# A change to a kernel

A Trainium2 kernel in Tile. Each change is traced through the code before it is run; then its result is given, and at the end why.

## The inputs

From the reference program:

~~~python
kernel_name = 'mk_seq_postln_d1_jaxref_r4_eff9ad'
_drawn_inputs = setup_inputs
def setup_inputs(seed: int=0):
    np.random.seed(seed)
    _w = jnp.asarray
    def _L0_attn_setup():
        import jax, jax.numpy as jnp
        import numpy as np
        import math
        def _alibi_slopes(n_heads):
            def pow2(n):
                start = 2 ** (-2 ** (-(math.log2(n) - 3)))
                return [start ** i for i in range(n)]
            if math.log2(n_heads).is_integer():
                slopes = pow2(n_heads)
            else:
                closest = 2 ** math.floor(math.log2(n_heads))
                slopes = pow2(closest) + _alibi_slopes(2 * closest).tolist()[0::2][:n_heads - closest]
            return np.asarray(slopes, dtype=np.float32)
        key = jax.random.key(seed)
        ks = jax.random.split(key, 4)
        B, L, D = (2, 512, 256)
        s = 1.0 / math.sqrt(D)
        return {'x': jax.random.normal(ks[0], (B, L, D), jnp.float32), 'Wqkv': jax.random.normal(ks[1], (D, 3 * D), jnp.float32) * s, 'bqkv': jnp.zeros((3 * D,), jnp.float32), 'Wout': jax.random.normal(ks[2], (D, D), jnp.float32) * s, 'bout': jnp.zeros((D,), jnp.float32)}
    _L0_attn_in = _L0_attn_setup()
    def _L0_ffn_setup():
        import math
        import jax, jax.numpy as jnp
        import numpy as np
        NUM_EXPERTS = 8
        TOP_K = 2
        CAPACITY_FACTOR = 1.0
        B, S, H, I = (4, 512, 256, 1024)
        key = jax.random.key(seed)
        k_x, k_rw, k_wi, k_wo = jax.random.split(key, 4)
        x = jax.random.normal(k_x, (B, S, H), dtype=jnp.float32)
        lim = math.sqrt(6.0 / (H + NUM_EXPERTS))
        router_w = jax.random.uniform(k_rw, (NUM_EXPERTS, H), minval=-lim, maxval=lim, dtype=jnp.float32)
        router_b = jnp.zeros((NUM_EXPERTS,), dtype=jnp.float32)
        experts_inter = jax.random.normal(k_wi, (NUM_EXPERTS - 1, H, I), dtype=jnp.float32) / math.sqrt(H)
        experts_out = jax.random.normal(k_wo, (NUM_EXPERTS - 1, I, H), dtype=jnp.float32) / math.sqrt(I)
        return {'x': x, 'router_w': router_w, 'router_b': router_b, 'experts_inter': experts_inter, 'experts_out': experts_out}
    _L0_ffn_in = _L0_ffn_setup()
    _d = {'L0_attn_x': _L0_attn_in['x'], 'L0_attn_Wqkv': _L0_attn_in['Wqkv'], 'L0_attn_bqkv': _L0_attn_in['bqkv'], 'L0_attn_Wout': _L0_attn_in['Wout'], 'L0_attn_bout': _L0_attn_in['bout'], 'L0_ffn_router_w': _L0_ffn_in['router_w'], 'L0_ffn_router_b': _L0_ffn_in['router_b'], 'L0_ffn_experts_inter': _L0_ffn_in['experts_inter'], 'L0_ffn_experts_out': _L0_ffn_in['experts_out']}
    _x0 = _d['L0_attn_x']
    _d['L0_attn_x'] = jax.random.normal(jax.random.fold_in(jax.random.key(seed), 1), (2, 2048, 256), dtype=_x0.dtype)
    del _x0
    return _d
def setup_inputs(seed=0):
    import zlib
    import numpy as np
    out = dict(_drawn_inputs(seed))
    spreads = {'L0_attn_bqkv': (0.0, 0.1), 'L0_attn_bout': (0.0, 0.1), 'L0_ffn_router_b': (0.0, 0.1)}
    factors = {}
    for name, (base, spread) in spreads.items():
        noise = np.random.default_rng([zlib.crc32(name.encode()), seed]).standard_normal(out[name].shape)
        drawn = base * np.exp(spread * noise) if base else spread * noise
        out[name] = jnp.asarray(drawn.astype(out[name].dtype))
    for name, factor in factors.items():
        out[name] = (out[name] * factor).astype(out[name].dtype)
    return out
~~~

## The kernel

This version passes the check below. Parts that the changes do not touch are left out, as marked.

~~~python
import math
from contextlib import ExitStack
import numpy as np
import concourse.bass as bass
import concourse.tile as tile
from concourse import mybir
from concourse._compat import with_exitstack
F32 = mybir.dt.float32
F32R = mybir.dt.float32r
I32 = mybir.dt.int32
U32 = mybir.dt.uint32
AF = mybir.ActivationFunctionType
ALU = mybir.AluOpType
AX = mybir.AxisListType
P = 128
B, L, D = 2, 2048, 256
H, HD = 16, 16
G = 4
HG = H // G
NT = B * L // P
TB = L // P
QB = 512
NQB = L // QB
NE, CAP, FF = 7, 512, 1024
NX = NE + 1
NSLOT = NE * CAP
NTOK = B * L
ROW = D + 2 * NX
EPS = 1e-5
SMALL_SCORE, SMALL_V, ZERO_EXP, SHIFT = 20.0, 1e6, 104.0, 40.0
NE_COLS, E_ZERO = 960, 416
def alibi_slopes():
    start = 2 ** (-(2 ** (-(math.log2(H) - 3))))
    return np.asarray([start**i for i in range(H)], dtype=np.float32)
def shape_constants():
# ... lines 36 to 41 left out
        inside, before, behind = (pos >= lo) & (pos < hi), pos < lo, pos >= hi
# ... lines 43 to 68 left out
    small = np.concatenate(
        [
# ... lines 71 to 75 left out
            np.tile(NX - np.arange(NX), (P, 1)),
            np.tile(CAP * np.arange(NX), (P, 1)),
            np.tile(np.arange(NX) < NE, (P, 1)),
            (NSLOT + p)[:, None],
            np.tile(NTOK * (np.arange(NX) < NE - 1), (P, 1)),
            P * np.arange(NT)[None, :] + p[:, None],
        ],
        axis=1,
    ).astype(np.float32)
    return {
        "c_q": np.tile(q1, (HG, 1)),
        "c_k": np.tile(k1, (HG, 1)),
# ... lines 88 to 97 left out
):
    nc = tc.nc
    slopes = alibi_slopes()
    const = ctx.enter_context(tc.tile_pool(name="const", bufs=1))
    small = ctx.enter_context(tc.tile_pool(name="small", bufs=2))
    ps_st = ctx.enter_context(tc.tile_pool(name="ps_st", bufs=3, space=bass.MemoryType.PSUM))
    ps_acc = ctx.enter_context(tc.tile_pool(name="ps_acc", bufs=2, space=bass.MemoryType.PSUM))
    dram = ctx.enter_context(tc.tile_pool(name="dram", bufs=1, space=bass.MemoryType.DRAM))
    xbuf = dram.tile([NSLOT + P, ROW], F32, name="xbuf")
    ybuf = dram.tile([2 * NTOK + P, D], F32, name="ybuf")
    zbuf = dram.tile([NTOK + P, D], F32, name="zbuf")
    qd = [[[dram.tile([8, 4, HD, QB], F32, name=f"qd_{b}_{m}_{i}") for i in range(NQB)] for m in range(2)] for b in range(B)]
    kd = [[[dram.tile([8, 4, HD, QB], F32, name=f"kd_{b}_{m}_{i}") for i in range(NQB)] for m in range(2)] for b in range(B)]
    vd = [[dram.tile([P, 4, D], F32, name=f"vd_{b}_{i}") for i in range(NQB)] for b in range(B)]
    def st_tile(name):
        return ps_st.tile([P, 2, QB], F32, tag="st", name=name)
    wqk_sb = const.tile([P, 2, 2, D], F32, name="wqk_sb")
    wv_sb = const.tile([P, 2, D], F32, name="wv_sb")
    wo_sb = const.tile([P, 2, D], F32, name="wo_sb")
    bqk_sb = const.tile([P, 2, 2], F32, name="bqk_sb")
    cs = const.tile([P, c_small.shape[1]], F32, name="cs")
    x_all = const.tile([P, NT, ROW], F32, name="x_all")
    p_rt = ctx.enter_context(tc.tile_pool(name="p_rt", bufs=2))
    p_xr = ctx.enter_context(tc.tile_pool(name="p_xr", bufs=1))
    pctx = ExitStack()
    p_x = pctx.enter_context(tc.tile_pool(name="p_x", bufs=2, side="right"))
    p_s = pctx.enter_context(tc.tile_pool(name="p_s", bufs=2, side="right"))
    p_s1 = pctx.enter_context(tc.tile_pool(name="p_s1", bufs=1, side="right"))
    actx = ExitStack()
    p_k = actx.enter_context(tc.tile_pool(name="p_k", bufs=3))
    p_q = actx.enter_context(tc.tile_pool(name="p_q", bufs=2))
    p_v = actx.enter_context(tc.tile_pool(name="p_v", bufs=2))
    p_e = actx.enter_context(tc.tile_pool(name="p_e", bufs=1))
    p_pr = actx.enter_context(tc.tile_pool(name="p_pr", bufs=6))
    p_t = actx.enter_context(tc.tile_pool(name="p_t", bufs=1))
    p_pair = actx.enter_context(tc.tile_pool(name="p_pair", bufs=4))
    def load_x(b, i):
        xb = p_x.tile([P, 2, QB], F32, tag="xb", name=f"xb_{b}_{i}")
        nc.sync.dma_start(out=xb, in_=xt[b].rearrange("(c p) l -> p c l", p=P)[:, :, i * QB : (i + 1) * QB])
        return xb
    for a, (w, bias) in enumerate(((wq, bq), (wk, bk))):
# ... lines 139 to 142 left out
    bv_sb = const.tile([P, D], F32, name="bv_sb")
    nc.scalar.dma_start(out=bv_sb, in_=bv.partition_broadcast(P))
    blk_f = p_s1.tile([P, P], F32, tag="vs", name="blk_f")
    nc.scalar.dma_start(out=blk_f, in_=c_blk)
    blk = const.tile([P, P], F32R, name="blk")
    nc.vector.tensor_copy(blk, blk_f)
    fk_sb = const.tile([P, 2, 12, H], F32, name="fk_sb")
    bo_sb = const.tile([P, D], F32, name="bo_sb")
    rb_sb = const.tile([P, NX], F32, name="rb_sb")
    rw_sb = const.tile([P, 2, NX], F32, name="rw_sb")
    fill = const.tile([P, 4, ROW], F32, name="fill")
    xv = x.rearrange("b (t p) d -> p (b t) d", p=P)
    def load_rest():
        nc.sync.dma_start(out=bo_sb, in_=bout.partition_broadcast(P))
        nc.sync.dma_start(out=wo_sb, in_=wo.rearrange("p (m e) -> p m e", m=2))
        nc.sync.dma_start(out=fk_sb, in_=c_fk)
        nc.sync.dma_start(out=cs, in_=c_small)
        nc.sync.dma_start(out=rb_sb, in_=rb.partition_broadcast(P))
        nc.sync.dma_start(out=rw_sb, in_=rw.rearrange("(c p) e -> p c e", p=P))
    def load_residual(i):
        xs = x_all[:, 4 * i : 4 * i + 4, 0:D]
        nc.sync.dma_start(out=xs, in_=xv[:, 4 * i : 4 * i + 4, :])
        nc.gpsimd.tensor_tensor(xs, xs, bo_sb.unsqueeze(1).to_broadcast([P, 4, D]), ALU.add)
    def clear_slots():
        for e in range(NE):
            nc.sync.dma_start(out=xbuf[e * CAP : (e + 1) * CAP, :].rearrange("(s p) d -> p s d", p=P), in_=fill)
    def make_fill():
        nc.gpsimd.memset(fill, 0.0)
        places = fill[:, :, D : D + NX].bitcast(U32)
        for e0, e1, spare_at in ((0, NE - 1, 2 * NTOK), (NE - 1, NX, NTOK)):
            nc.gpsimd.tensor_scalar(
                places[:, :, e0:e1],
                token[:, 0:1].unsqueeze(2).to_broadcast([P, 4, e1 - e0]),
                float(spare_at),
                None,
                ALU.add,
            )
    at = 0
    def part(n):
        nonlocal at
        at += n
        return cs[:, at - n : at]
    ident, ones, before = part(P), part(P), part(P)
    part(32 + G)
    rank, first_slot, computes, spare, second_at = part(NX), part(NX), part(NX), part(1), part(NX)
    token = part(NT)
    keep_w = const.tile([P, NT], F32, name="keep_w")
    base = const.tile([P, 5, NX], F32, name="base")
    bad = const.tile([1, 2], F32, name="bad")
    n2 = const.tile([P, B, 2, 2, NQB], F32, name="n2")
    vm = const.tile([P, B, NQB, 2], F32, name="vm")
    def rstd(var, n, name):
        ve = small.tile([P, n], F32, tag=f"ve{n}", name=f"ve_{name}")
        s0 = small.tile([P, n], F32, tag=f"s0{n}", name=f"s0_{name}")
        r0 = small.tile([P, n], F32, tag=f"r0{n}", name=f"r0_{name}")
        nc.vector.tensor_scalar(ve, var, EPS, None, ALU.add)
        nc.vector.tensor_scalar(s0.bitcast(I32), ve.bitcast(I32), 1, None, ALU.arith_shift_right)
        nc.vector.tensor_scalar(r0.bitcast(I32), s0.bitcast(I32), -1.0, float(0x5F3759DF), ALU.mult, ALU.add)
        for _ in range(3):
            nc.vector.tensor_mul(s0, r0, r0)
            nc.vector.tensor_mul(s0, s0, ve)
            nc.vector.tensor_scalar(s0, s0, -0.5, 1.5, ALU.mult, ALU.add)
            nc.vector.tensor_mul(r0, r0, s0)
        return r0
    def project_qk(b, m, i, xb):
        n0 = f"{b}_{m}_{i}"
        hi = p_s.tile([P, 2, QB], F32R, tag="hi", name=f"hi_{n0}")
        lo = p_s.tile([P, 2, QB], F32R, tag="lo", name=f"lo_{n0}")
        for a, dst in ((1, kd), (0, qd)):
# ... lines 212 to 223 left out
        sq = p_s1.tile([P, 2, QB], F32R, tag="sq", name=f"sq_{n0}")
# ... lines 225 to 227 left out
        ps = st_tile(f"nrm_{n0}")
# ... lines 229 to 231 left out
    def project_v(b, i, xb):
        vs = p_s1.tile([P, 4, D], F32, tag="vs", name=f"vs_{b}_{i}")
# ... lines 234 to 257 left out
    def project_all(b):
        for i in range(NQB):
            xb = load_x(b, i)
            yield 1
            for m in range(2):
                yield from project_qk(b, m, i, xb)
                yield 2
            yield from project_v(b, i, xb)
            yield 2
    def project_half(b, m):
        for i in range(NQB):
            xb = load_x(b, i)
            yield 1
            yield from project_qk(b, m, i, xb)
            yield 3
    def find_flag():
        mx = small.tile([P, B, 2, 2], F32, tag="mx", name="mx")
        pr = small.tile([P, B * 2], F32, tag="mxp", name="mxp")
        top = small.tile([P, 2], F32, tag="mxt", name="mxt")
        nc.vector.tensor_reduce(mx, n2, AX.X, ALU.max)
        nc.vector.tensor_tensor(
            pr.rearrange("p (b m) -> p b m", m=2), mx[:, :, :, 0], mx[:, :, :, 1], ALU.mult
        )
        nc.vector.tensor_reduce(top[:, 0:1], pr, AX.X, ALU.max)
        nc.vector.tensor_reduce(top[:, 1:2], vm.rearrange("p b i h -> p (b i h)"), AX.X, ALU.max)
        nc.vector.tensor_scalar(top[:, 0:1], top[:, 0:1], 0.99 / (4 * SMALL_SCORE) ** 2 / 0.98, None, ALU.mult)
        nc.vector.tensor_scalar(top[:, 1:2], top[:, 1:2], 1.0 / SMALL_V, None, ALU.mult)
        nc.vector.tensor_reduce(top[:, 0:1], top, AX.X, ALU.max)
        yield 4
        ps = st_tile("flag_t")
        nc.tensor.transpose(ps[0:1, 0, 0:P], top[:, 0:1], ident)
        one = small.tile([1, 1], F32, tag="one", name="one")
        nc.vector.tensor_reduce(one, ps[0:1, 0, 0:P], AX.X, ALU.max)
        nc.vector.tensor_scalar(bad[:, 0:1], one, 1.0, None, ALU.is_gt)
    def reach(g, hp):
        return int((2 * SMALL_SCORE + ZERO_EXP) / slopes[4 * g + 2 * hp + 1]) + 1
# ... lines 294 to 314 left out
        after = []
# ... lines 316 to 323 left out
        made, fill = [[]], 0
# ... lines 325 to 340 left out
    def later(gen, wait=0):
        waiting.append([step + wait, gen])
    def pump():
        for w in waiting:
            if w[0] <= step:
                try:
                    wait = next(w[1])
                except StopIteration:
                    waiting.remove(w)
                    return
                if wait is not None:
                    w[0] = step + wait
                    return
    def finish(gen):
        for w in [w for w in waiting if w[1] is gen]:
            waiting.remove(w)
        for _ in gen:
            pass
    def project_out(b, m, n, at_t):
        ps = st_tile(f"o_{b}_{m}_{n}").rearrange("p a (u e) -> p (a u) e", e=D)
        for u in range(4):
            nc.tensor.matmul(ps[:, u, :], at_t[:, u * P : (u + 1) * P], wo_sb[:, m, :], start=True, stop=True)
        xs = x_all[:, b * TB + 4 * n : b * TB + 4 * n + 4, 0:D]
        nc.vector.tensor_tensor(xs, ps, xs, ALU.add)
        if m == 1:
            yield from route(b, n)
        yield 0
    def unit_tiles(b, g):
        ks = [p_k.tile([P, L], F32R, tag="k", name=f"k_{b}_{g}_{hp}") for hp in range(2)]
        return ks, p_v.tile([P, TB, HG * HD], F32, tag="vu", name=f"vu_{b}_{g}")
    def load_keys(b, g, i, ks):
        for hp in range(2):
            h0 = 4 * (g % 2) + 2 * hp
            nc.sync.dma_start(
                out=ks[hp][:, i * QB : (i + 1) * QB].bitcast(F32),
                in_=kd[b][g // 2][i][h0 : h0 + 2].rearrange("h r d c -> (h r d) c"),
            )
    def load_values(b, g, i, vu):
        nc.sync.dma_start(
            out=vu[:, 4 * i : 4 * i + 4, :], in_=vd[b][i][:, :, g * HG * HD : (g + 1) * HG * HD]
        )
    def load_unit(b, g):
        ks, vu = unit_tiles(b, g)
        for i in range(NQB):
            load_keys(b, g, i, ks)
        for i in range(NQB):
            load_values(b, g, i, vu)
        return ks, vu
    def load_tables(b, g):
        e = p_e.tile([P, HG, NE_COLS], F32, tag="e", name=f"e_{b}_{g}")
        nc.sync.dma_start(out=e, in_=c_e[HG * g : HG * g + HG].rearrange("h p x -> p h x"))
        f = None
        if g:
            f = p_e.tile([P, 2, QB], F32, tag="f", name=f"f_{b}_{g}")
            nc.sync.dma_start(out=f, in_=c_fq[g])
        return e, f
    def load_q(b, g, n):
        q = p_q.tile([P, 2, QB], F32R, tag="q", name=f"q_{b}_{g}_{n}")
        for hp in range(2):
            h0 = 4 * (g % 2) + 2 * hp
            nc.sync.dma_start(
                out=q[:, hp, :].bitcast(F32), in_=qd[b][g // 2][n][h0 : h0 + 2].rearrange("h r d c -> (h r d) c")
            )
        return q
    def values(b, g, n, vu):
        va = p_v.tile([P, TB, HG, 32], F32, tag="va", name=f"va_{b}_{g}_{n}")
# ... lines 407 to 416 left out
        for t0, t1, f in parts:
# ... lines 418 to 449 left out
    def block(b, g, n, ks, va, e_t, f_t, q_t):
        n0 = f"{b}_{g}_{n}"
# ... lines 452 to 459 left out
        accs, sums = {}, []
        def acc(kind):
            if kind not in accs:
                accs[kind] = ps_acc.tile([P, QB], F32, tag="acc", name=f"acc_{n0}_{kind}")
            return accs[kind]
        def done(kind):
            a = accs.pop(kind)
            if kind in "BA":
                w = p_t.tile([P, QB], F32, tag=f"w{kind}", name=f"w{kind}_{n0}")
# ... lines 469 to 477 left out
            turned = p_t.tile([P, QB // 32, 32], F32, tag="turned", name=f"turned_{n0}")
            nc.vector.transpose(turned.rearrange("p b r -> p (b r)"), r)
            rec = small.tile([P, QB // 32], F32, tag="rec", name=f"rec_{n0}")
            nc.vector.reciprocal(rec, turned[:, :, HD])
            half = g % 2
            if not half:
                pairs[b, n] = p_pair.tile([P, QB // 32, 2, HD], F32, tag="pair", name=f"pair_{n0}")
# ... lines 485 to 490 left out
            if half:
                at_t = p_t.tile([P, QB], F32, tag="at", name=f"at_{n0}")
# ... lines 493 to 496 left out
        for i in range(max(len(p_) for p_ in packed)):
            made = []
            for hp in range(2):
# ... lines 500 to 514 left out
                pr = p_pr.tile([P, 2, QB], F32, tag="pr", name=f"pr_{n0}_{i}_{hp}")
# ... lines 516 to 528 left out
    def route(b, n):
# ... lines 530 to 532 left out
        t0 = b * TB + 4 * n
        n0 = f"{b}_{n}"
        mv = p_rt.tile([P, 4, 2], F32, tag="mv", name=f"mv_{n0}")
        for u in range(4):
            st6 = small.tile([P, 6], F32, tag="st6", name=f"st6_{n0}_{u}")
            nc.vector.bn_stats(st6, x_all[:, t0 + u, 0:D])
            nc.vector.bn_aggr(mv[:, u, :], st6)
        rs = rstd(mv[:, :, 1], 4, f"ln1_{n0}")
# ... lines 541 to 544 left out
        ps = st_tile(f"rt_{n0}")
# ... lines 546 to 550 left out
        xr = p_xr.tile([P, 2, QB], F32, tag="xr", name=f"xr_{n0}")
# ... lines 552 to 564 left out
        def wide(name):
            return p_rt.tile(full, F32, tag=name, name=f"{name}_{n0}")
        def thin(name):
            return p_rt.tile([P, 4], F32, tag=name, name=f"{name}_{n0}")
        def over_e(a):
            return a.unsqueeze(2).to_broadcast(full)
        def over_t(a):
            return a.unsqueeze(1).to_broadcast(full)
        lg = wide("lg")
# ... lines 574 to 584 left out
        tmp, rest, mask = wide("tmp"), wide("rest"), wide("mask")
        hot = []
# ... lines 587 to 606 left out
        nc.vector.tensor_copy(x_all[:, t0 : t0 + 4, D + NX : ROW], tmp)
        nc.vector.tensor_tensor(rest, hot[1], over_t(second_at), ALU.mult)
        nc.vector.tensor_tensor(
            x_all[:, t0 : t0 + 4, D : D + NX].bitcast(U32), rest, over_e(token[:, t0 : t0 + 4]), ALU.add
        )
        yield 4
        while len(routed) < NQB * b + n:
            yield None
        ps = st_tile(f"cnt_{n0}")
# ... lines 616 to 632 left out
        slot_i = p_rt.tile([P, 2, 4], U32, tag="slot", name=f"slot_{n0}")
# ... lines 634 to 645 left out
        if (b, n) == (B - 1, NQB - 2):
            one = small.tile([1, 1], F32, tag="one", name="fill")
# ... lines 648 to 652 left out
    NC = FF // P
    def load_expert(e):
        w1_sb = p_w.tile([P, 2, FF], F32, tag="w1", name=f"w1_{e}")
        w2_sb = p_w.tile([P, NC, D], F32, tag="w2", name=f"w2_{e}")
        nc.sync.dma_start(out=w1_sb, in_=w1[e].rearrange("(c p) f -> p c f", p=P))
        nc.sync.dma_start(out=w2_sb, in_=w2[e].rearrange("(c p) d -> p c d", p=P))
        return w1_sb, w2_sb
    mctx = ExitStack()
    mctx.enter_context(tc.manual_schedule(engines={mybir.EngineType.PE, mybir.EngineType.Activation}))
# ... lines 662 to 664 left out
    va_first = p_v.tile([P, TB, HG, 32], F32, tag="va", name="va_0_0_0")
    nc.gpsimd.memset(va_first[:, :, :, HD:32], 1.0)
    def load_first(i):
        load_keys(0, 0, i, ks)
        load_values(0, 0, i, vu)
        sl = slice(4 * i, 4 * i + 4)
        nc.gpsimd.tensor_copy(
            va_first[:, sl, :, 0:HD], vu[:, sl, :].rearrange("p t (j d) -> p t j d", j=HG)
        )
        ready.append(i)
    def first_block(i):
        gen = project_qk(0, 0, i, xbs[i])
        next(gen)
        next(gen)
        if i == 0:
            q_first.append(load_q(0, 0, 0))
        for _ in project_v(0, i, xbs[i]):
            pass
        if i + 2 < NQB:
            xbs.append(load_x(0, i + 2))
        load_first(i)
        return gen
    def other_blocks(gen):
        for i in range(2, NQB):
            yield 0
            nxt_gen = first_block(i)
            yield 0
            for _ in gen:
                yield 0
            gen = nxt_gen
        for _ in gen:
            yield 0
        yield from project_half(0, 1)
# ... lines 698 to 701 left out
    for _ in gen0:
# ... lines 703 to 710 left out
    for u, (b, g, blocks) in enumerate(units):
# ... lines 712 to 737 left out
        if (b, g) == (0, 1):
            later(second)
            for buf in (ybuf, zbuf):
                for i in range(0, buf.shape[0] - P, 4 * P):
                    nc.sync.dma_start(
                        out=buf[i : i + 4 * P, :].rearrange("(s p) d -> p s d", p=P), in_=fill[:, :, 0:D]
                    )
        if (b, g) == (0, G - 1):
            later(find_flag())
        if (b, g) == (1, 0):
            pctx.close()
            p_w = ctx.enter_context(tc.tile_pool(name="p_w", bufs=2, side="right"))
# ... lines 750 to 752 left out
    while len(routed) < B * NQB - 1:
        step += 1
        pump()
    while len(waiting) > 1:
        step += 1
        pump()
    actx.close()
    p_f = ctx.enter_context(tc.tile_pool(name="p_f", bufs=2))
    p_y = ctx.enter_context(tc.tile_pool(name="p_y", bufs=3))
    U = 8
    def expert_x(e):
        xe = p_f.tile([P, CAP // P, ROW], F32, tag="xe", name=f"xe_{e}")
        nc.sync.dma_start(out=xe, in_=xbuf[e * CAP : (e + 1) * CAP, :].rearrange("(s p) d -> p s d", p=P))
        return xe
    def transpose_xe(e, xe):
        ps = st_tile(f"xep_{e}")
        for c in range(2):
            for s in range(CAP // P):
                nc.tensor.transpose(ps[:, c, s * P : (s + 1) * P], xe[:, s, c * P : (c + 1) * P], ident)
        xet = p_f.tile([P, 2, CAP], F32, tag="xet", name=f"xet_{e}")
        nc.vector.tensor_copy(xet, ps)
        return xet
    xe = expert_x(0)
    xet = transpose_xe(0, xe)
    for e in range(NE):
        w1_sb, w2_sb = expert_w.pop(e)
        if e + 1 < NE:
            expert_w[e + 1] = load_expert(e + 1)
            xe_next = expert_x(e + 1)
        ht = p_f.tile([P, NC, CAP], F32, tag="ht", name=f"ht_{e}")
        for f in range(NC // 2):
# ... lines 784 to 793 left out
            if f % 2:
                nc.vector.tensor_relu(ht[:, 2 * f : 2 * f + 2, :], ps)
            else:
                nc.scalar.activation(ht[:, 2 * f : 2 * f + 2, :], ps, AF.Relu)
            step += 3
            pump()
        if e + 1 < NE:
            xet_next = transpose_xe(e + 1, xe_next)
        if e == NE - 1:
            for i in range(NT // U):
                xs = x_all[:, U * i : U * i + U, 0:D]
                for u in range(U):
                    nc.vector.tensor_scalar(
                        xs[:, u, :], xs[:, u, :], keep_w[:, U * i + u : U * i + u + 1], None, ALU.mult
                    )
                for k in range(2):
                    y = p_y.tile([P, U, D], F32, tag="y", name=f"y_{i}_{k}")
                    r0 = k * NTOK + i * U * P
                    nc.sync.dma_start(out=y, in_=ybuf[r0 : r0 + U * P, :].rearrange("(s p) d -> p s d", p=P))
                    (nc.gpsimd if k else nc.vector).tensor_tensor(xs, xs, y, ALU.add)
        ps = st_tile(f"y_{e}").rearrange("p a (u d) -> p (a u) d", d=D)
        ye = p_f.tile([P, CAP // P, D], F32, tag="ye", name=f"ye_{e}")
        for s in (0, 2, 1, 3):
            for f in range(NC):
                nc.tensor.matmul(
                    ps[:, s, :], ht[:, f, s * P : (s + 1) * P], w2_sb[:, f, :], start=(f == 0), stop=(f == NC - 1)
                )
            nc.scalar.mul(ye[:, s, :], ps[:, s, :], xe[:, s, D + NX + e : D + NX + e + 1])
            nc.gpsimd.indirect_dma_start(
                out=(ybuf if e < NE - 1 else zbuf)[:, :],
                out_offset=bass.IndirectOffsetOnAxis(ap=xe[:, s, D + e : D + e + 1].bitcast(U32), axis=0),
                in_=ye[:, s, :],
                in_offset=None,
            )
        if e + 1 < NE:
            xe, xet = xe_next, xet_next
# ... lines 830 to 833 left out
    of = out.rearrange("b (t p) d -> p (b t) d", p=P)
    for i in range(NT // U):
        y = p_y.tile([P, U, D], F32, tag="y", name=f"y_{i}_2")
        nc.sync.dma_start(out=y, in_=zbuf[i * U * P : (i + 1) * U * P, :].rearrange("(s p) d -> p s d", p=P))
        xs = x_all[:, U * i : U * i + U, 0:D]
        (nc.gpsimd if i % 2 else nc.vector).tensor_tensor(xs, xs, y, ALU.add)
        mv = small.tile([P, U, 2], F32, tag="mv2", name=f"mv2_{i}")
        for u in range(U):
            st6 = small.tile([P, 6], F32, tag="st6", name=f"st6o_{i}_{u}")
            nc.vector.bn_stats(st6, xs[:, u, :])
            nc.vector.bn_aggr(mv[:, u, :], st6)
        rs = rstd(mv[:, :, 1], U, f"ln2_{i}")
        off = small.tile([P, U], F32, tag="off2", name=f"off2_{i}")
        nc.vector.scalar_tensor_tensor(off, mv[:, :, 0], -1.0, rs, ALU.mult, ALU.mult)
        for u in range(U):
            nc.scalar.activation(
                xs[:, u, :], xs[:, u, :], AF.Identity, bias=off[:, u : u + 1], scale=rs[:, u : u + 1]
            )
        nc.sync.dma_start(out=of[:, U * i : U * i + U, :], in_=xs)
@with_exitstack
def general_path(ctx, tc, x, wq, wk, wv, wo, bq, bk, bv, bout, rw, rb, w1, w2, c_q, c_k, c_dist, c_small, out):
    nc = tc.nc
    slopes = alibi_slopes()
    const = ctx.enter_context(tc.tile_pool(name="g_const", bufs=1))
    small = ctx.enter_context(tc.tile_pool(name="g_small", bufs=2))
    ps_st = ctx.enter_context(tc.tile_pool(name="g_ps_st", bufs=3, space=bass.MemoryType.PSUM))
    ps_acc = ctx.enter_context(tc.tile_pool(name="g_ps_acc", bufs=2, space=bass.MemoryType.PSUM))
    dram = ctx.enter_context(tc.tile_pool(name="g_dram", bufs=1, space=bass.MemoryType.DRAM))
    xbuf = dram.tile([NSLOT + P, D], F32, name="gp_xbuf")
    ybuf = dram.tile([NSLOT + P, D], F32, name="gp_ybuf")
    def st_tile(name):
        return ps_st.tile([P, 2, QB], F32, tag="st", name=name)
    x_all = const.tile([P, NT, D], F32, name="gp_x_all")
    cs = const.tile([P, c_small.shape[1]], F32, name="gp_cs")
# ... lines 868 to 870 left out
    wq_sb = const.tile([P, 2, G, P], F32, name="gp_wq_sb")
    wk_sb = const.tile([P, 2, G, P], F32, name="gp_wk_sb")
    wv_sb = const.tile([P, 2, D], F32, name="gp_wv_sb")
    wo_sb = const.tile([P, G, D], F32, name="gp_wo_sb")
# ... lines 875 to 877 left out
    bq_sb = const.tile([P, G], F32, name="gp_bq_sb")
    bk_sb = const.tile([P, G], F32, name="gp_bk_sb")
    nc.scalar.dma_start(out=bq_sb, in_=bq)
    nc.scalar.dma_start(out=bk_sb, in_=bk)
    cq_sb = const.tile([P, L], F32, name="gp_cq_sb")
    ck_sb = const.tile([P, L], F32, name="gp_ck_sb")
# ... lines 884 to 887 left out
    bv_sb = const.tile([P, D], F32, name="gp_bv_sb")
    bo_sb = const.tile([P, D], F32, name="gp_bo_sb")
    rb_sb = const.tile([P, NX], F32, name="gp_rb_sb")
# ... lines 891 to 893 left out
    dist_sb = const.tile([P, 4, QB], F32, name="gp_dist_sb")
    nc.scalar.dma_start(out=dist_sb, in_=c_dist.rearrange("p (o q) -> p o q", o=4))
    nc.scalar.dma_start(out=wo_sb, in_=wo.rearrange("p (g e) -> p g e", g=G))
    rw_sb = const.tile([P, 2, NX], F32, name="gp_rw_sb")
    nc.scalar.dma_start(out=rw_sb, in_=rw.rearrange("(c p) e -> p c e", p=P))
    at = 0
    def part(n):
        nonlocal at
        at += n
        return cs[:, at - n : at]
    ident, ones, before = part(P), part(P), part(P)
    heads, kscale = part(32), part(G)
    rank, first_slot, computes, spare = part(NX), part(NX), part(NX), part(1)
    zero = const.tile([P, 4, D], F32, name="gp_zero")
# ... lines 908 to 911 left out
    slot_i = const.tile([P, NT, 2], U32, name="gp_slot_i")
    weight = const.tile([P, NT, 2], F32, name="gp_weight")
    keep_w = const.tile([P, NT], F32, name="gp_keep_w")
    base = const.tile([P, NX], F32, name="gp_base")
    nc.vector.memset(base, 0.0)
    def rstd(var, n, name):
        ve = small.tile([P, n], F32, tag=f"ve{n}", name=f"gp_ve_{name}")
        s0 = small.tile([P, n], F32, tag=f"s0{n}", name=f"gp_s0_{name}")
        r0 = small.tile([P, n], F32, tag=f"r0{n}", name=f"gp_r0_{name}")
        nc.vector.tensor_scalar(ve, var, EPS, None, ALU.add)
        nc.scalar.activation(s0, ve, AF.Sqrt)
        nc.vector.reciprocal(r0, s0)
        nc.vector.tensor_mul(ve, ve, r0)
        nc.vector.tensor_add(s0, s0, ve)
        nc.vector.reciprocal(r0, s0)
        nc.vector.tensor_scalar(r0, r0, 2.0, None, ALU.mult)
        return r0
    p_rt = ctx.enter_context(tc.tile_pool(name="g_p_rt", bufs=1))
    actx = ExitStack()
    p_xt = actx.enter_context(tc.tile_pool(name="g_p_xt", bufs=1))
    p_qk = actx.enter_context(tc.tile_pool(name="g_p_qk", bufs=2))
    p_pr = actx.enter_context(tc.tile_pool(name="g_p_pr", bufs=3))
    p_one = actx.enter_context(tc.tile_pool(name="g_p_one", bufs=1))
    xts = {}
    def transpose_x(b):
        xt = p_xt.tile([P, 2, L], F32, tag="xt", name=f"gp_xt_{b}")
# ... lines 938 to 948 left out
    def project(b, g):
# ... lines 950 to 952 left out
        n0 = f"{b}_{g}"
        qt = p_qk.tile([P, L], F32, tag="qt", name=f"gp_qt_{n0}")
        kt = p_qk.tile([P, L], F32, tag="kt", name=f"gp_kt_{n0}")
        va = p_qk.tile([P, TB, HG, 32], F32, tag="va", name=f"gp_va_{n0}")
        kx = p_one.tile([P, L], F32, tag="kx", name=f"gp_kx_{n0}")
# ... lines 958 to 967 left out
        ps = st_tile(f"gp_v_{n0}")
# ... lines 969 to 988 left out
    def shift(b, g, qt, kt):
        n0 = f"{b}_{g}"
        for t in range(TB):
            mx = small.tile([P, HG, NQB], F32, tag="mx", name=f"gp_mx_{n0}_{t}")
# ... lines 993 to 1015 left out
            top = small.tile([P, HG], F32, tag="top", name=f"gp_top_{n0}_{t}")
            row = small.tile([P, HG, 32], F32, tag="row", name=f"gp_row_{n0}_{t}")
# ... lines 1018 to 1024 left out
    def attend(b, g, qt, kt, va, at_t, n):
        n0 = f"{b}_{g}_{n}"
        acc = ps_acc.tile([P, QB], F32, tag="acc", name=f"gp_acc_{n0}")
        for t in range(TB):
            for hp in range(2):
# ... lines 1030 to 1049 left out
                pr = p_pr.tile([P, 2, QB], F32, tag="pr", name=f"gp_pr_{n0}_{t}_{hp}")
# ... lines 1051 to 1056 left out
        den = p_one.tile([P, QB], F32, tag="den", name=f"gp_den_{n0}")
# ... lines 1058 to 1060 left out
    def project_out(b, g, at_t):
        for i in range(TB // 4):
            ps = st_tile(f"gp_o_{b}_{g}_{i}").rearrange("p a (u e) -> p (a u) e", e=D)
            for u in range(4):
                t = 4 * i + u
                nc.tensor.matmul(ps[:, u, :], at_t[:, t * P : (t + 1) * P], wo_sb[:, g, :], start=True, stop=True)
            xs = x_all[:, b * TB + 4 * i : b * TB + 4 * i + 4, :]
            nc.vector.tensor_tensor(xs, ps, xs, ALU.add)
    def route(b):
        t0 = b * TB
        mv = p_rt.tile([P, TB, 2], F32, tag="mv", name=f"gp_mv_{b}")
        for t in range(TB):
            st6 = small.tile([P, 6], F32, tag="st6", name=f"gp_st6_{b}_{t}")
            nc.vector.bn_stats(st6, x_all[:, t0 + t, :])
            nc.vector.bn_aggr(mv[:, t, :], st6)
        rs = rstd(mv[:, :, 1], TB, f"ln1_{b}")
        lg = p_rt.tile([P, TB, NX], F32, tag="lg", name=f"gp_lg_{b}")
        for i in range(TB // 4):
# ... lines 1079 to 1085 left out
            xr = p_rt.tile([P, 2, QB], F32, tag="xr", name=f"gp_xr_{b}_{i}")
# ... lines 1087 to 1104 left out
        def wide(name):
            return p_rt.tile(full, F32, tag=name, name=f"gp_{name}_{b}")
        def thin(name):
            return p_rt.tile([P, TB], F32, tag=name, name=f"gp_{name}_{b}")
        def over_e(a):
            return a.unsqueeze(2).to_broadcast(full)
        def over_t(a):
            return a.unsqueeze(1).to_broadcast(full)
        top, tot = thin("top"), thin("tot")
# ... lines 1114 to 1119 left out
        tmp, mask = wide("tmp"), wide("mask")
        hot = []
# ... lines 1122 to 1136 left out
        ps = st_tile(f"gp_cnt_{b}")
# ... lines 1138 to 1140 left out
        cnt = p_rt.tile([P, NX, TB], F32, tag="cnt", name=f"gp_cnt_{b}")
        inc = p_rt.tile([P, NX, TB], F32, tag="inc", name=f"gp_inc_{b}")
# ... lines 1143 to 1182 left out
    for u, (b, g) in enumerate(units):
        qt, kt, va = made
        shift(b, g, qt, kt)
        at_t = p_qk.tile([P, L], F32, tag="at", name=f"gp_at_{b}_{g}")
# ... lines 1187 to 1195 left out
    p_w = ctx.enter_context(tc.tile_pool(name="g_p_w", bufs=2))
    p_f = ctx.enter_context(tc.tile_pool(name="g_p_f", bufs=2))
    NC = FF // P
    for e in range(NE):
        w1_sb = p_w.tile([P, 2, FF], F32, tag="w1", name=f"gp_w1_{e}")
        w2_sb = p_w.tile([P, NC, D], F32, tag="w2", name=f"gp_w2_{e}")
        nc.sync.dma_start(out=w1_sb, in_=w1[e].rearrange("(c p) f -> p c f", p=P))
        nc.scalar.dma_start(out=w2_sb, in_=w2[e].rearrange("(c p) d -> p c d", p=P))
        xe = p_f.tile([P, CAP // P, D], F32, tag="xe", name=f"gp_xe_{e}")
        nc.sync.dma_start(out=xe, in_=xbuf[e * CAP : (e + 1) * CAP, :].rearrange("(s p) d -> p s d", p=P))
        ps = st_tile(f"gp_xep_{e}")
# ... lines 1207 to 1209 left out
        xet = p_f.tile([P, 2, CAP], F32, tag="xet", name=f"gp_xet_{e}")
        nc.vector.tensor_copy(xet, ps)
        ht = p_f.tile([P, NC, CAP], F32, tag="ht", name=f"gp_ht_{e}")
# ... lines 1213 to 1227 left out
        ps = st_tile(f"gp_y_{e}").rearrange("p a (u d) -> p (a u) d", d=D)
# ... lines 1229 to 1233 left out
        ye = p_f.tile([P, CAP // P, D], F32, tag="ye", name=f"gp_ye_{e}")
        nc.scalar.copy(ye, ps)
        nc.sync.dma_start(out=ybuf[e * CAP : (e + 1) * CAP, :].rearrange("(s p) d -> p s d", p=P), in_=ye)
    of = out.rearrange("b (t p) d -> p (b t) d", p=P)
    p_y = ctx.enter_context(tc.tile_pool(name="g_p_y", bufs=8))
    for i in range(NT // 4):
        mv = small.tile([P, 4, 2], F32, tag="mv2", name=f"gp_mv2_{i}")
        for u in range(4):
# ... lines 1242 to 1244 left out
            for k in range(2):
                y = p_y.tile([P, D], F32, tag="y", name=f"gp_y_{t}_{k}")
# ... lines 1247 to 1256 left out
            st6 = small.tile([P, 6], F32, tag="st6", name=f"gp_st6o_{t}")
            nc.vector.bn_stats(st6, xs)
            nc.vector.bn_aggr(mv[:, u, :], st6)
        rs = rstd(mv[:, :, 1], 4, f"ln2_{i}")
# ... lines 1261 to 1264 left out
def heads_apart(a):
    a = a.reshape(*a.shape[:-1], H, HD)
    return np.concatenate([a, np.zeros_like(a)], axis=-1).reshape(*a.shape[:-2], H * 32)
def kernel(**inputs):
# ... lines 1269 to 1297 left out
    args = {k: nc.dram_tensor(f"in_{k}", v.shape, F32, kind="ExternalInput").ap() for k, v in arrays.items()}
    out = nc.dram_tensor("out_0", (B, L, D), F32, kind="ExternalOutput").ap()
# ... lines 1300 to 1303 left out
    with tile.TileContext(nc) as tc, tc.tile_pool(name="flags", bufs=1) as flags:
        flag = flags.tile([1, 1], I32, name="flag")
# ... lines 1306 to 1313 left out
~~~

## The check

Each version is built for the chip and then run in the instruction-level simulator with its race detector on. The run must end, and the outputs must be finite and agree with the reference within bounds. A version can fail by a data race, a semaphore race, a deadlock, NaN or inf, wrong values, a read of memory that it has not written, or a refusal by the build. The simulator fills memory that was never written with NaN and refuses most reads of bytes that still belong to an earlier tile. Tile gives a tile its slot at its first write; tiles of one tag take their slots in the order in which the code first writes them, while other ready work may be reordered; a deadlock over slots is found when the kernel is built.

## Change 1, to the kernel above

~~~diff
--- before.py
+++ after.py
@@ -25,7 +25,7 @@
 NX = NE + 1
 NSLOT = NE * CAP
 NTOK = B * L
-ROW = D + 2 * NX
+ROW = D + NE + 1
 EPS = 1e-5
 SMALL_SCORE, SMALL_V, ZERO_EXP, SHIFT = 20.0, 1e6, 104.0, 40.0
 NE_COLS, E_ZERO = 960, 416
@@ -77,7 +77,6 @@
             np.tile(CAP * np.arange(NX), (P, 1)),
             np.tile(np.arange(NX) < NE, (P, 1)),
             (NSLOT + p)[:, None],
-            np.tile(NTOK * (np.arange(NX) < NE - 1), (P, 1)),
             P * np.arange(NT)[None, :] + p[:, None],
         ],
         axis=1,
@@ -104,8 +103,7 @@
     ps_acc = ctx.enter_context(tc.tile_pool(name="ps_acc", bufs=2, space=bass.MemoryType.PSUM))
     dram = ctx.enter_context(tc.tile_pool(name="dram", bufs=1, space=bass.MemoryType.DRAM))
     xbuf = dram.tile([NSLOT + P, ROW], F32, name="xbuf")
-    ybuf = dram.tile([2 * NTOK + P, D], F32, name="ybuf")
-    zbuf = dram.tile([NTOK + P, D], F32, name="zbuf")
+    abuf = dram.tile([NTOK, D], F32, name="abuf")
     qd = [[[dram.tile([8, 4, HD, QB], F32, name=f"qd_{b}_{m}_{i}") for i in range(NQB)] for m in range(2)] for b in range(B)]
     kd = [[[dram.tile([8, 4, HD, QB], F32, name=f"kd_{b}_{m}_{i}") for i in range(NQB)] for m in range(2)] for b in range(B)]
     vd = [[dram.tile([P, 4, D], F32, name=f"vd_{b}_{i}") for i in range(NQB)] for b in range(B)]
@@ -163,20 +161,16 @@
         xs = x_all[:, 4 * i : 4 * i + 4, 0:D]
         nc.sync.dma_start(out=xs, in_=xv[:, 4 * i : 4 * i + 4, :])
         nc.gpsimd.tensor_tensor(xs, xs, bo_sb.unsqueeze(1).to_broadcast([P, 4, D]), ALU.add)
+        nc.gpsimd.tensor_copy(x_all[:, 4 * i : 4 * i + 4, D + NE].bitcast(U32), token[:, 4 * i : 4 * i + 4])
     def clear_slots():
         for e in range(NE):
             nc.sync.dma_start(out=xbuf[e * CAP : (e + 1) * CAP, :].rearrange("(s p) d -> p s d", p=P), in_=fill)
     def make_fill():
         nc.gpsimd.memset(fill, 0.0)
-        places = fill[:, :, D : D + NX].bitcast(U32)
-        for e0, e1, spare_at in ((0, NE - 1, 2 * NTOK), (NE - 1, NX, NTOK)):
-            nc.gpsimd.tensor_scalar(
-                places[:, :, e0:e1],
-                token[:, 0:1].unsqueeze(2).to_broadcast([P, 4, e1 - e0]),
-                float(spare_at),
-                None,
-                ALU.add,
-            )
+        nc.gpsimd.tensor_copy(fill[:, :, D + NE].bitcast(U32), token[:, NT - 4 : NT])
+        nc.sync.dma_start(
+            out=abuf[NTOK - QB : NTOK, :].rearrange("(s p) d -> p s d", p=P), in_=fill[:, :, 0:D]
+        )
     at = 0
     def part(n):
         nonlocal at
@@ -184,7 +178,7 @@
         return cs[:, at - n : at]
     ident, ones, before = part(P), part(P), part(P)
     part(32 + G)
-    rank, first_slot, computes, spare, second_at = part(NX), part(NX), part(NX), part(1), part(NX)
+    rank, first_slot, computes, spare = part(NX), part(NX), part(NX), part(1)
     token = part(NT)
     keep_w = const.tile([P, NT], F32, name="keep_w")
     base = const.tile([P, 5, NX], F32, name="base")
@@ -604,11 +598,12 @@
         nc.vector.tensor_scalar(keep_w[:, t0 : t0 + 4], tmp[:, :, NE], 1.0, None, ALU.add)
         if last:
             return
-        nc.vector.tensor_copy(x_all[:, t0 : t0 + 4, D + NX : ROW], tmp)
-        nc.vector.tensor_tensor(rest, hot[1], over_t(second_at), ALU.mult)
-        nc.vector.tensor_tensor(
-            x_all[:, t0 : t0 + 4, D : D + NX].bitcast(U32), rest, over_e(token[:, t0 : t0 + 4]), ALU.add
+        nc.vector.tensor_copy(x_all[:, t0 : t0 + 4, D : D + NE], tmp[:, :, 0:NE])
+        kept = p_xr.tile([P, 4, D], F32, tag="xr", name=f"kept_{n0}")
+        nc.gpsimd.tensor_tensor(
+            kept, x_all[:, t0 : t0 + 4, 0:D], keep_w[:, t0 : t0 + 4].unsqueeze(2).to_broadcast([P, 4, D]), ALU.mult
         )
+        nc.sync.dma_start(out=abuf[t0 * P : t0 * P + QB, :].rearrange("(s p) d -> p s d", p=P), in_=kept)
         yield 4
         while len(routed) < NQB * b + n:
             yield None
@@ -737,11 +732,6 @@
             loaded = nxt, load_tables(nb, ng), q_next
         if (b, g) == (0, 1):
             later(second)
-            for buf in (ybuf, zbuf):
-                for i in range(0, buf.shape[0] - P, 4 * P):
-                    nc.sync.dma_start(
-                        out=buf[i : i + 4 * P, :].rearrange("(s p) d -> p s d", p=P), in_=fill[:, :, 0:D]
-                    )
         if (b, g) == (0, G - 1):
             later(find_flag())
         if (b, g) == (1, 0):
@@ -758,8 +748,11 @@
         pump()
     actx.close()
     p_f = ctx.enter_context(tc.tile_pool(name="p_f", bufs=2))
-    p_y = ctx.enter_context(tc.tile_pool(name="p_y", bufs=3))
+    p_y = ctx.enter_context(tc.tile_pool(name="p_y", bufs=4))
     U = 8
+    FIRST = 3
+    of = out.rearrange("b (t p) d -> p (b t) d", p=P)
+    out_rows = out.rearrange("b l d -> (b l) d")
     def expert_x(e):
         xe = p_f.tile([P, CAP // P, ROW], F32, tag="xe", name=f"xe_{e}")
         nc.sync.dma_start(out=xe, in_=xbuf[e * CAP : (e + 1) * CAP, :].rearrange("(s p) d -> p s d", p=P))
@@ -771,11 +764,98 @@
                 nc.tensor.transpose(ps[:, c, s * P : (s + 1) * P], xe[:, s, c * P : (c + 1) * P], ident)
         xet = p_f.tile([P, 2, CAP], F32, tag="xet", name=f"xet_{e}")
         nc.vector.tensor_copy(xet, ps)
-        return xet
+        to = p_y.tile([P, CAP // P], U32, tag="to", name=f"to_{e}")
+        nc.vector.tensor_copy(to, xe[:, :, D + NE].bitcast(U32))
+        return xet, to
+    def gather_sums(e, to):
+        sums = p_f.tile([P, CAP // P, D], F32, tag="sums", name=f"sums_{e}")
+        for s in range(CAP // P):
+            nc.gpsimd.indirect_dma_start(
+                out=sums[:, s, :],
+                out_offset=None,
+                in_=abuf[:, :],
+                in_offset=bass.IndirectOffsetOnAxis(ap=to[:, s : s + 1], axis=0),
+            )
+        return sums
+    def scatter(rows, to, s, dst):
+        nc.gpsimd.indirect_dma_start(
+            out=dst,
+            out_offset=bass.IndirectOffsetOnAxis(ap=to[:, s : s + 1], axis=0),
+            in_=rows[:, s, :],
+            in_offset=None,
+        )
+    def stats(xs, mv, name):
+        for u in range(xs.shape[1]):
+            st6 = small.tile([P, 6], F32, tag="st6", name=f"st6_{name}_{u}")
+            nc.vector.bn_stats(st6, xs[:, u, :])
+            nc.vector.bn_aggr(mv[:, u, :], st6)
+    def normed(e, ye, s0, s1):
+        n = s1 - s0
+        mv = small.tile([P, n, 2], F32, tag=f"mve{n}", name=f"mve_{e}_{s0}")
+        stats(ye[:, s0:s1, :], mv, f"e{e}_{s0}")
+        rs = rstd(mv[:, :, 1], n, f"e{e}_{s0}")
+        for s in range(s0, s1):
+            nc.vector.tensor_scalar(
+                zs[e][:, s, :], ye[:, s, :], mv[:, s - s0, 0:1], rs[:, s - s0 : s - s0 + 1], ALU.subtract, ALU.mult
+            )
+    chunks = [range(i, min(i + U, NT - 4)) for i in range(0, NT - 4, U)] + [range(NT - 4, NT)]
+    rows, scales = {}, {}
+    def read_sums():
+        for i, ts in enumerate(chunks[:-1]):
+            y = p_y.tile([P, U, D], F32, tag="y", name=f"y_{i}")
+            rows[i] = y[:, 0 : len(ts), :]
+            nc.sync.dma_start(
+                out=rows[i], in_=abuf[ts[0] * P : (ts[-1] + 1) * P, :].rearrange("(s p) d -> p s d", p=P)
+            )
+    def take_stats(i, half):
+        n = len(chunks[i])
+        if half == 0:
+            scales[i] = small.tile([P, n, 2], F32, tag=f"mv2{n}", name=f"mv2_{i}")
+        part_ = range(4 * half, min(4 * half + 4, n))
+        if i == len(chunks) - 1 and half == 0:
+            rows[i] = x_all[:, NT - 4 : NT, 0:D]
+            for u in range(4):
+                nc.vector.tensor_scalar(
+                    rows[i][:, u, :], rows[i][:, u, :], keep_w[:, NT - 4 + u : NT - 3 + u], None, ALU.mult
+                )
+        if len(part_):
+            stats(rows[i][:, part_[0] : part_[-1] + 1, :], scales[i][:, part_[0] : part_[-1] + 1, :], f"o{i}_{half}")
+        if half == 1:
+            mv = scales[i]
+            rs = rstd(mv[:, :, 1], n, f"ln2_{i}")
+            off = small.tile([P, n], F32, tag=f"off2{n}", name=f"off2_{i}")
+            nc.vector.scalar_tensor_tensor(off, mv[:, :, 0], -1.0, rs, ALU.mult, ALU.mult)
+            scales[i] = rs, off
+    def apply(i):
+        rs, off = scales[i]
+        for u in range(len(chunks[i])):
+            xs = rows[i][:, u, :]
+            nc.scalar.activation(xs, xs, AF.Identity, bias=off[:, u : u + 1], scale=rs[:, u : u + 1])
+        nc.scalar.dma_start(out=of[:, chunks[i][0] : chunks[i][-1] + 1, :], in_=rows[i])
+    def scatter_out(e):
+        for s in range(CAP // P):
+            scatter(zs[e], tos[e], s, out_rows[:, :])
+    between = {}
+    def put(e, slot, *call):
+        between.setdefault((e, slot), []).append(call)
+    put(FIRST, 0, read_sums)
+    for i in range(len(chunks)):
+        e, at_ = ((FIRST + 1, 0), (FIRST + 1, 3), (FIRST + 2, 0), (FIRST + 2, 2), (FIRST + 2, 4))[i]
+        put(e, at_, take_stats, i, 0)
+        put(e, at_ + 1, take_stats, i, 1)
+        put(e, at_ + 3, apply, i)
+    put(FIRST + 2, 7, scatter_out, FIRST)
+    put(FIRST + 2, 7, scatter_out, FIRST + 1)
+    def run(e, slot):
+        for call in between.pop((e, slot), ()):
+            call[0](*call[1:])
+    zs, tos = {}, {}
     xe = expert_x(0)
-    xet = transpose_xe(0, xe)
+    xet, to = transpose_xe(0, xe)
+    sums = gather_sums(0, to)
     for e in range(NE):
         w1_sb, w2_sb = expert_w.pop(e)
+        tos[e] = to
         if e + 1 < NE:
             expert_w[e + 1] = load_expert(e + 1)
             xe_next = expert_x(e + 1)
@@ -791,65 +871,41 @@
                         start=(c == 0),
                         stop=(c == 1),
                     )
-            if f % 2:
-                nc.vector.tensor_relu(ht[:, 2 * f : 2 * f + 2, :], ps)
-            else:
-                nc.scalar.activation(ht[:, 2 * f : 2 * f + 2, :], ps, AF.Relu)
+            nc.scalar.activation(ht[:, 2 * f : 2 * f + 2, :], ps, AF.Relu)
             step += 3
             pump()
+            run(e, f)
         if e + 1 < NE:
-            xet_next = transpose_xe(e + 1, xe_next)
-        if e == NE - 1:
-            for i in range(NT // U):
-                xs = x_all[:, U * i : U * i + U, 0:D]
-                for u in range(U):
-                    nc.vector.tensor_scalar(
-                        xs[:, u, :], xs[:, u, :], keep_w[:, U * i + u : U * i + u + 1], None, ALU.mult
-                    )
-                for k in range(2):
-                    y = p_y.tile([P, U, D], F32, tag="y", name=f"y_{i}_{k}")
-                    r0 = k * NTOK + i * U * P
-                    nc.sync.dma_start(out=y, in_=ybuf[r0 : r0 + U * P, :].rearrange("(s p) d -> p s d", p=P))
-                    (nc.gpsimd if k else nc.vector).tensor_tensor(xs, xs, y, ALU.add)
+            xet_next, to_next = transpose_xe(e + 1, xe_next)
         ps = st_tile(f"y_{e}").rearrange("p a (u d) -> p (a u) d", d=D)
         ye = p_f.tile([P, CAP // P, D], F32, tag="ye", name=f"ye_{e}")
-        for s in (0, 2, 1, 3):
+        if e >= FIRST:
+            zs[e] = p_y.tile([P, CAP // P, D], F32, tag="zs", name=f"zs_{e}")
+        for i, s in enumerate((0, 2, 1, 3)):
             for f in range(NC):
                 nc.tensor.matmul(
                     ps[:, s, :], ht[:, f, s * P : (s + 1) * P], w2_sb[:, f, :], start=(f == 0), stop=(f == NC - 1)
                 )
-            nc.scalar.mul(ye[:, s, :], ps[:, s, :], xe[:, s, D + NX + e : D + NX + e + 1])
-            nc.gpsimd.indirect_dma_start(
-                out=(ybuf if e < NE - 1 else zbuf)[:, :],
-                out_offset=bass.IndirectOffsetOnAxis(ap=xe[:, s, D + e : D + e + 1].bitcast(U32), axis=0),
-                in_=ye[:, s, :],
-                in_offset=None,
+            nc.vector.scalar_tensor_tensor(
+                ye[:, s, :], ps[:, s, :], xe[:, s, D + e : D + e + 1], sums[:, s, :], ALU.mult, ALU.add
             )
+            if e < NE - 1:
+                scatter(ye, to, s, abuf[:, :])
+            else:
+                normed(e, ye, s, s + 1)
+                scatter(zs[e], to, s, out_rows[:, :])
+            run(e, NC // 2 + i)
         if e + 1 < NE:
-            xe, xet = xe_next, xet_next
+            xe, xet, to = xe_next, xet_next, to_next
+            sums = gather_sums(e + 1, to)
+            if e >= FIRST:
+                normed(e, ye, 0, CAP // P)
+            if e == FIRST + 2:
+                scatter_out(e)
     while waiting:
         step += 1
         pump()
     mctx.close()
-    of = out.rearrange("b (t p) d -> p (b t) d", p=P)
-    for i in range(NT // U):
-        y = p_y.tile([P, U, D], F32, tag="y", name=f"y_{i}_2")
-        nc.sync.dma_start(out=y, in_=zbuf[i * U * P : (i + 1) * U * P, :].rearrange("(s p) d -> p s d", p=P))
-        xs = x_all[:, U * i : U * i + U, 0:D]
-        (nc.gpsimd if i % 2 else nc.vector).tensor_tensor(xs, xs, y, ALU.add)
-        mv = small.tile([P, U, 2], F32, tag="mv2", name=f"mv2_{i}")
-        for u in range(U):
-            st6 = small.tile([P, 6], F32, tag="st6", name=f"st6o_{i}_{u}")
-            nc.vector.bn_stats(st6, xs[:, u, :])
-            nc.vector.bn_aggr(mv[:, u, :], st6)
-        rs = rstd(mv[:, :, 1], U, f"ln2_{i}")
-        off = small.tile([P, U], F32, tag="off2", name=f"off2_{i}")
-        nc.vector.scalar_tensor_tensor(off, mv[:, :, 0], -1.0, rs, ALU.mult, ALU.mult)
-        for u in range(U):
-            nc.scalar.activation(
-                xs[:, u, :], xs[:, u, :], AF.Identity, bias=off[:, u : u + 1], scale=rs[:, u : u + 1]
-            )
-        nc.sync.dma_start(out=of[:, U * i : U * i + U, :], in_=xs)
 @with_exitstack
 def general_path(ctx, tc, x, wq, wk, wv, wo, bq, bk, bv, bout, rw, rb, w1, w2, c_q, c_k, c_dist, c_small, out):
     nc = tc.nc
~~~

### Trace

1. The hunks in order.
- `ROW` goes from 272 to 264: weights in columns 256..262, a token index in column 263.
- `second_at` leaves `c_small` and the `part` list.
- `ybuf` and `zbuf` give way to `abuf` [4096, 256] in DRAM.
- `load_residual` writes column 263 of `x_all` on GpSimd from `token`.
- `make_fill` puts `token[:, 28:32]` in column 263 and zeroes `abuf` rows 3584..4095.
- `route` copies weights, makes `kept` (pool `p_xr`, tag `xr`, one slot) and stores it to `abuf`.
- The zeroing loop goes.
- `p_y` gets 4 slots, with tags `to`, `y`, `zs`; new tags `sums` in `p_f`, `mve*`, `mv2*`, `off2*`, `ve1`, `s01`, `r01` in `small`.
- The expert loop gathers from and scatters to `abuf`, puts every Relu on ScalarE, runs the `between` calls and scatters to `out`.
- The final loop goes.

Most of `route`, and the calls of `make_fill`, `load_residual` and `clear_slots`, are left out.

2. Do the `cs` columns still line up? One `NX`-wide block leaves `shape_constants` and one `part(NX)` leaves the kernel, so `token` still follows `spare`. `general_path` stops at `spare`, which has not moved.

3. Who writes `abuf` before `gather_sums(0, to)`? `route` stores rows `t0 * P` to `t0 * P + 512` for `t0` = 0, 4, ..., 24, that is rows 0..3583. The new lines follow `if last: return`, and `make_fill` writes 3584..4095. The loop `while len(routed) < B * NQB - 1` finishes seven routes before the first gather, so the whole tile is written.

4. Does `kept` stall on tag `xr`? Both tiles are 4096 bytes a partition. `xr` feeds the logits, which precede `keep_w`, and `kept` needs `keep_w`. `kept` is released by a GpSimd multiply and one SP store, neither of which needs a later route's `xr`.

5. What do empty slots do? Slot (s, p) of `fill` carries token (28+s)·128+p, rows 3584..4095, distinct within one DMA as the Trainium skill, "DMA: Bandwidth & Descriptors", demands of a scatter. With `x` and weight zero, `ye = 0·0 + sums = 0`, and `normed` gives 0·rstd(1e-5) = 0, which is finite. But `scatter(zs[e], ..., out_rows)` would then write zeros over output rows that `apply(4)` has written from `x_all[:, 28:32]`. This happens only if an expert 3..6 has unfilled slots after 3584 tokens, about 896 assignments per expert against a capacity of 512. The flag for that case lies in the partly left-out lines 646 to 652; the printed lines do not force a fault here.

6. Is the arithmetic complete? `read_sums` runs at (3, 0), after the scatters of experts 0..2 and before those of expert 3. A token with experts {1, 4} gets a partial row from `apply`, and `scatter_out(4)` overwrites it with the norm of kept + y1 + y4. For {3, 5}, `gather_sums(5)` follows the scatter of expert 3, and `scatter_out(5)` follows `scatter_out(3)`. The schedule is `apply` 0..4 at (4,3), (4,6), (5,3), (5,5), (5,7), then `scatter_out` 3 and 4 at (5,7), 5 after that trip, 6 inside its trip. Every `apply` is traced before every scatter to `out`. Scatters of one expert hit distinct tokens; those of different experts overlap in `out`, and the ordering rests on Tile's write-after-write tracking of the whole access pattern `out_rows[:, :]`, not on the queue.

7. Slots of `y`, `zs`, `to`, `sums`. `chunks` has lengths 8, 8, 8, 4, 4. `read_sums` takes four `y` tiles for four slots. `zs` 3..6 also take four. `to_7` does not exist; `to_6` is written in trip 5 while `to_3`, `to_4`, `to_5` are live: four. `to_5` replaces `to_1`, released long before. `sums_{e+1}` alternates with `sums_e` in two slots.

8. Slots in `small` (two per tag), run by hand in write order. `rstd` returns `r0`, tag `r0{n}`, live until its last reader.
- n = 8: `ln2_0` at (4,1) is read at (4,3); `ln2_1` at (4,4) is read at (4,6); `ln2_2` at (5,1) reuses the first slot, whose reader was traced earlier.
- n = 4: `normed(3)` and `normed(4)` release theirs at once on VectorE. `ln2_3` is written at (5,3), read at (5,5). `ln2_4` is written at (5,5), where the list is `apply 3`, `take_stats 4 1`, and read at (5,7). `normed(5)` comes after.

Could the last route intervene? Its `rstd(..., 4, ...)` uses the same tags through `pump()`. Pumps run 4 times a trip from trip 0, `step` rising by 3; even a route `r04` at (5,3) would precede `run(5,3)`. Tags `mv24` and `off24` hold two tiles each, `mv28` tiles die at half 1. No third live tile turns up.

9. Is `keep_w[:, 28:32]` written before `take_stats(4, 0)` at (5,4)? By then 24 pumps have run on the one waiting generator, 72 steps. The removed code read the same columns after 28 pumps. The yields that decide it are left out; the printed ones wait 4 steps or fewer.

10. In-order ScalarE and PE under `manual_schedule`. `apply(0)` sits on ScalarE after the Relu of (4,3) and needs VectorE statistics on `y_0`, whose load needs only scatters 0..2. `apply(2)` at (5,3) needs `take_stats` at (5,0..1), traced after `normed(4)`, which depends on earlier PE work. The scatter of expert 3 waits for `read_sums`, and SP issues those loads behind `expert_x(4)`, which needs `xe_2` released in trip 2. Each wait points backward in program order.

11. Legality. `scalar_tensor_tensor` has one PSUM input, `ps[:, s, :]`, within the limit in the Trainium skill, "PSUM — Partial Sum Buffer"; its SBUF operands start at partition 0. Pieces s = 0,1 share one bank and 2,3 the other; the VectorE read against the next `start=True` group in the same bank is a same-tile, same-bank pair that Tile serialises, and `first_mm` clears bits, not data. GpSimd touches SBUF only. The copy of `to` is U32 to U32 with values under 4096, exact in fp32. Both `apply` scalars are F32. The gathers run on GpSimd, F32 to F32, indices 0..4095.

12. SBUF in the expert phase, bytes a partition. `p_y`: 4·8192 + 4·4096 + small, about 49.3 K, up from 24.6 K. `p_f`: 2·(4224 + 4096 + 16384 + 4096 + 4096) = 65.8 K. `p_w`: 2·16384 = 32.8 K. `const`: `x_all` 33792, weights 8192, `fill` 4224, `cs` about 1.9 K, `fk_sb` 1536, others about 3 K, in all about 53 K. `p_xr` 4096, `p_rt` and `small` a few K. The sum is near 209,000 bytes against about 212,992. Closer: `p_y` 49152+128, `p_f` 65792, `p_w` 32768, `const` about 52,700, `p_xr` 4096 give 204,640; `p_rt` and `small` hold some 30 tags of at most 128 bytes, twice, under 6,000. About 210,000 at most, so it fits narrowly.

13. Weighing. No fault is certain on the printed lines. Possible ones, by order met: a refusal for space with some 3 KiB of margin; a race on `out` between `apply` stores and scatters; wrong rows from empty slots. The riskiest new access is `scatter_out(FIRST)` over rows stored by `apply`, closed by `put(FIRST + 2, 7, scatter_out, FIRST)` landing after `apply(4)` in the same list, on a tracked tensor. The version should pass.

Verdict before the run: it passes the check (chance of passing: 66 in 100).

### Result

The version passed the check.

## Why change 1 passed

A near version read memory that it had not written, or went out of bounds:

~~~text
RuntimeError: Attempt to read data for sbuf tensor x_all_120 (id: 12) accessed memory that's partially uninitialized
~~~

From that version to this one:

~~~diff
--- before.py
+++ after.py
@@ -26,5 +26,5 @@
 NSLOT = NE * CAP
 NTOK = B * L
-ROW = D + 2 * NX
+ROW = D + NE + 1
 EPS = 1e-5
 SMALL_SCORE, SMALL_V, ZERO_EXP, SHIFT = 20.0, 1e6, 104.0, 40.0
@@ -162,5 +162,5 @@
         nc.sync.dma_start(out=xs, in_=xv[:, 4 * i : 4 * i + 4, :])
         nc.gpsimd.tensor_tensor(xs, xs, bo_sb.unsqueeze(1).to_broadcast([P, 4, D]), ALU.add)
-        nc.gpsimd.tensor_copy(x_all[:, 4 * i : 4 * i + 4, D].bitcast(U32), token[:, 4 * i : 4 * i + 4])
+        nc.gpsimd.tensor_copy(x_all[:, 4 * i : 4 * i + 4, D + NE].bitcast(U32), token[:, 4 * i : 4 * i + 4])
     def clear_slots():
         for e in range(NE):
@@ -168,5 +168,5 @@
     def make_fill():
         nc.gpsimd.memset(fill, 0.0)
-        nc.gpsimd.tensor_copy(fill[:, :, D].bitcast(U32), token[:, NT - 4 : NT])
+        nc.gpsimd.tensor_copy(fill[:, :, D + NE].bitcast(U32), token[:, NT - 4 : NT])
         nc.sync.dma_start(
             out=abuf[NTOK - QB : NTOK, :].rearrange("(s p) d -> p s d", p=P), in_=fill[:, :, 0:D]
@@ -599,5 +599,5 @@
         if last:
             return
-        nc.vector.tensor_copy(x_all[:, t0 : t0 + 4, D + NX : ROW], tmp)
+        nc.vector.tensor_copy(x_all[:, t0 : t0 + 4, D : D + NE], tmp[:, :, 0:NE])
         kept = p_xr.tile([P, 4, D], F32, tag="xr", name=f"kept_{n0}")
         nc.gpsimd.tensor_tensor(
@@ -766,5 +766,5 @@
         nc.vector.tensor_copy(xet, ps)
         to = p_y.tile([P, CAP // P], U32, tag="to", name=f"to_{e}")
-        nc.vector.tensor_copy(to, xe[:, :, D].bitcast(U32))
+        nc.vector.tensor_copy(to, xe[:, :, D + NE].bitcast(U32))
         return xet, to
     def gather_sums(e, to):
@@ -888,5 +888,5 @@
                 )
             nc.vector.scalar_tensor_tensor(
-                ye[:, s, :], ps[:, s, :], xe[:, s, D + NX + e : D + NX + e + 1], sums[:, s, :], ALU.mult, ALU.add
+                ye[:, s, :], ps[:, s, :], xe[:, s, D + e : D + e + 1], sums[:, s, :], ALU.mult, ALU.add
             )
             if e < NE - 1:
~~~

The most fragile place is the tail of each `x_all` row. In the near version `ROW = D + 2 * NX` made a row 272 wide. It wrote `0:D`, the token in column `D` (256) and the weights in `D + NX : ROW` (264..271). Columns 257..263 had lost their writer, the `D : D + NX` add that the change removes from `route`. The message reports a read of `x_all_120` that is "partially uninitialized". It does not name the reader, which is likely the copy of whole rows into `xbuf` in the left-out end of `route`, since `xbuf` is `[NSLOT + P, ROW]`. In the original kernel that add filled 256..263.

This version has `ROW = D + NE + 1` = 264. `tensor_copy(x_all[:, t0 : t0 + 4, D : D + NE], tmp[:, :, 0:NE])` fills 256..262, and `load_residual` fills `D + NE` = 263, so routed rows are written in full. The readers moved to match: `xe[:, :, D + NE]` and `xe[:, s, D + e : D + e + 1]`, where `e` ≤ 6 reaches at most 262.

The rule comes from the message: every byte a whole-row copy covers must have been written, padding included. The pass is a simulator result; a chip run was not run.

The trace in hindsight. Steps 3, 6 and 8 carried the forecast, but no step checked that every `x_all` column has a writer; step 1 only listed the layout.

Step 7, "`to_5` replaces `to_1`, released long before", holds. Step 12 has one false bound: 30 tags of at most 128 bytes, twice, may reach 7,680 bytes, not "under 6,000", so "about 210,000 at most" does not follow. The printed tags of `p_rt` and `small` do keep to 128 bytes where their shapes are shown, but left-out lines may hold others. Its other sums recount: `p_y` is 32768+16384 plus `to`, and the printed `const` tiles come to about 52,800.

Steps 5 and 9 rested on left-out lines; step 6 on Tile's DRAM tracking. The pass settles space, slot cycles, the order on `out`, and `keep_w` timing in the simulator. Empty slots are settled for these inputs only.

To carry over. When a change removes or moves the writers of columns in a packed row such as `x_all[..., ROW]`, list every column up to `ROW` with its writer, because a whole-row copy reads the unused columns too and the simulator refuses unwritten bytes.
